# Double-buffered normalized rows, earlier router and logits steps, and a smaller DMA scratch in the fused Mamba and MoE kernel

A Trainium2 kernel in raw Bass, reviewed for correctness before it was run.

## The reference

~~~python
import numpy as np
import jax
import jax.numpy as jnp
def _softmax(x, axis=-1):
    return jax.nn.softmax(x, axis=axis)
def _gelu(x):
    return jax.nn.gelu(x, approximate=True)
def _silu(x):
    return jax.nn.silu(x)
def _sigmoid(x):
    return jax.nn.sigmoid(x)
def _layernorm(x, axis=-1, eps=1e-05):
    m = jnp.mean(x, axis=axis, keepdims=True)
    v = jnp.var(x, axis=axis, keepdims=True)
    return (x - m) / jnp.sqrt(v + eps)
def _scatter_add(tgt, idx, src, axis=0):
    return tgt.at[idx].add(src)
def _segment_sum(src, seg, n):
    return jax.ops.segment_sum(src, seg, n)
kernel_name = 'mk_prb_d1_jaxref_r8_3e673c'
def setup_inputs(seed: int=0):
    np.random.seed(seed)
    _w = jnp.asarray
    def _L0_attn_setup():
        import jax, jax.numpy as jnp
        from jax import lax
        import numpy as np
        D_MODEL, D_STATE, D_CONV, EXPAND = (128, 16, 4, 2)
        D_INNER = EXPAND * D_MODEL
        DT_RANK = (D_MODEL + 15) // 16
        B, L = (2, 256)
        def layernorm(x, g, b, eps=1e-05):
            mu = jnp.mean(x, -1, keepdims=True)
            var = jnp.mean((x - mu) ** 2, -1, keepdims=True)
            return (x - mu) * lax.rsqrt(var + eps) * g + b
        def mamba(x, in_w, conv_w, conv_b, x_w, dt_w, dt_b, A_log, Dp, out_w):
            Bb, Ll, _ = x.shape
            xz = x @ in_w.T
            xi, z = jnp.split(xz, 2, axis=-1)
            xc = jnp.transpose(xi, (0, 2, 1))
            xc = lax.conv_general_dilated(xc, conv_w[:, None, :], (1,), [(D_CONV - 1, 0)], dimension_numbers=('NCH', 'OIH', 'NCH'), feature_group_count=D_INNER)
            xc = xc + conv_b[None, :, None]
            xi = jax.nn.silu(jnp.transpose(xc, (0, 2, 1)))
            dbc = xi @ x_w.T
            dt, Bm, Cm = jnp.split(dbc, [DT_RANK, DT_RANK + D_STATE], axis=-1)
            delta = jax.nn.softplus(dt @ dt_w.T + dt_b)
            A = -jnp.exp(A_log)
            def step(h, inp):
                d_t, B_t, C_t, u_t = inp
                dA = jnp.exp(d_t[..., None] * A)
                h = h * dA + (d_t * u_t)[..., None] * B_t[:, None, :]
                y = jnp.einsum('bdn,bn->bd', h, C_t)
                return (h, y)
            h0 = jnp.zeros((Bb, D_INNER, D_STATE), x.dtype)
            _, ys = lax.scan(step, h0, (jnp.swapaxes(delta, 0, 1), jnp.swapaxes(Bm, 0, 1), jnp.swapaxes(Cm, 0, 1), jnp.swapaxes(xi, 0, 1)))
            y = jnp.swapaxes(ys, 0, 1) + xi * Dp
            y = y * jax.nn.silu(z)
            return y @ out_w.T
        key = jax.random.key(seed)
        ks = jax.random.split(key, 20)
        s = lambda fan: 1.0 / np.sqrt(fan)
        def mamba_params(k):
            kk = jax.random.split(k, 8)
            return dict(in_w=jax.random.normal(kk[0], (2 * D_INNER, D_MODEL)) * s(D_MODEL), conv_w=jax.random.normal(kk[1], (D_INNER, D_CONV)) * s(D_CONV), conv_b=jnp.zeros((D_INNER,)), x_w=jax.random.normal(kk[2], (DT_RANK + 2 * D_STATE, D_INNER)) * s(D_INNER), dt_w=jax.random.normal(kk[3], (D_INNER, DT_RANK)) * s(DT_RANK), dt_b=jax.random.normal(kk[4], (D_INNER,)) * 0.1, A_log=jnp.log(jnp.arange(1, D_STATE + 1, dtype=jnp.float32))[None, :] * jnp.ones((D_INNER, 1)), D=jnp.ones((D_INNER,)), out_w=jax.random.normal(kk[5], (D_MODEL, D_INNER)) * s(D_INNER))
        f = mamba_params(ks[1])
        b = mamba_params(ks[2])
        inp = {'x': jax.random.normal(ks[0], (B, L, D_MODEL)), 'ln_g': jnp.ones((D_MODEL,)), 'ln_b': jnp.zeros((D_MODEL,)), 'combine_w': jax.random.normal(ks[3], (D_MODEL, 2 * D_MODEL)) * s(2 * D_MODEL), 'combine_b': jnp.zeros((D_MODEL,))}
        for name, p in (('f', f), ('b', b)):
            for k2, v in p.items():
                inp[f'{name}_{k2}'] = v
        return inp
    _L0_attn_in = _L0_attn_setup()
    def _L0_ffn_setup():
        import jax, jax.numpy as jnp
        import numpy as np
        S, B, H, I, E = (64, 2, 128, 352, 8)
        key = jax.random.key(seed)
        ks = jax.random.split(key, 5)
        return {'hidden_states': jax.random.normal(ks[0], (S, B, H), dtype=jnp.float32), 'router_w': jax.random.normal(ks[1], (E, H), dtype=jnp.float32) * 0.02, 'gate_w': jax.random.normal(ks[2], (E, I, H), dtype=jnp.float32) * 0.02, 'up_w': jax.random.normal(ks[3], (E, I, H), dtype=jnp.float32) * 0.02, 'down_w': jax.random.normal(ks[4], (E, H, I), dtype=jnp.float32) * 0.02}
    _L0_ffn_in = _L0_ffn_setup()
    _d = {'L0_attn_x': _L0_attn_in['x'], 'L0_attn_ln_g': _L0_attn_in['ln_g'], 'L0_attn_ln_b': _L0_attn_in['ln_b'], 'L0_attn_combine_w': _L0_attn_in['combine_w'], 'L0_attn_combine_b': _L0_attn_in['combine_b'], 'L0_attn_f_in_w': _L0_attn_in['f_in_w'], 'L0_attn_f_conv_w': _L0_attn_in['f_conv_w'], 'L0_attn_f_conv_b': _L0_attn_in['f_conv_b'], 'L0_attn_f_x_w': _L0_attn_in['f_x_w'], 'L0_attn_f_dt_w': _L0_attn_in['f_dt_w'], 'L0_attn_f_dt_b': _L0_attn_in['f_dt_b'], 'L0_attn_f_A_log': _L0_attn_in['f_A_log'], 'L0_attn_f_D': _L0_attn_in['f_D'], 'L0_attn_f_out_w': _L0_attn_in['f_out_w'], 'L0_attn_b_in_w': _L0_attn_in['b_in_w'], 'L0_attn_b_conv_w': _L0_attn_in['b_conv_w'], 'L0_attn_b_conv_b': _L0_attn_in['b_conv_b'], 'L0_attn_b_x_w': _L0_attn_in['b_x_w'], 'L0_attn_b_dt_w': _L0_attn_in['b_dt_w'], 'L0_attn_b_dt_b': _L0_attn_in['b_dt_b'], 'L0_attn_b_A_log': _L0_attn_in['b_A_log'], 'L0_attn_b_D': _L0_attn_in['b_D'], 'L0_attn_b_out_w': _L0_attn_in['b_out_w'], 'L0_ffn_router_w': _L0_ffn_in['router_w'], 'L0_ffn_gate_w': _L0_ffn_in['gate_w'], 'L0_ffn_up_w': _L0_ffn_in['up_w'], 'L0_ffn_down_w': _L0_ffn_in['down_w']}
    _x0 = _d['L0_attn_x']
    _d['L0_attn_x'] = jax.random.normal(jax.random.fold_in(jax.random.key(seed), 1), (8, 512, 128), dtype=_x0.dtype)
    del _x0
    return _d
def reference(L0_attn_x, L0_attn_ln_g, L0_attn_ln_b, L0_attn_combine_w, L0_attn_combine_b, L0_attn_f_in_w, L0_attn_f_conv_w, L0_attn_f_conv_b, L0_attn_f_x_w, L0_attn_f_dt_w, L0_attn_f_dt_b, L0_attn_f_A_log, L0_attn_f_D, L0_attn_f_out_w, L0_attn_b_in_w, L0_attn_b_conv_w, L0_attn_b_conv_b, L0_attn_b_x_w, L0_attn_b_dt_w, L0_attn_b_dt_b, L0_attn_b_A_log, L0_attn_b_D, L0_attn_b_out_w, L0_ffn_router_w, L0_ffn_gate_w, L0_ffn_up_w, L0_ffn_down_w):
    def _L0_attn_ref(x, ln_g, ln_b, combine_w, combine_b, f_in_w, f_conv_w, f_conv_b, f_x_w, f_dt_w, f_dt_b, f_A_log, f_D, f_out_w, b_in_w, b_conv_w, b_conv_b, b_x_w, b_dt_w, b_dt_b, b_A_log, b_D, b_out_w):
        import jax, jax.numpy as jnp
        from jax import lax
        import numpy as np
        D_MODEL, D_STATE, D_CONV, EXPAND = (128, 16, 4, 2)
        D_INNER = EXPAND * D_MODEL
        DT_RANK = (D_MODEL + 15) // 16
        B, L = (2, 256)
        def layernorm(x, g, b, eps=1e-05):
            mu = jnp.mean(x, -1, keepdims=True)
            var = jnp.mean((x - mu) ** 2, -1, keepdims=True)
            return (x - mu) * lax.rsqrt(var + eps) * g + b
        def mamba(x, in_w, conv_w, conv_b, x_w, dt_w, dt_b, A_log, Dp, out_w):
            Bb, Ll, _ = x.shape
            xz = x @ in_w.T
            xi, z = jnp.split(xz, 2, axis=-1)
            xc = jnp.transpose(xi, (0, 2, 1))
            xc = lax.conv_general_dilated(xc, conv_w[:, None, :], (1,), [(D_CONV - 1, 0)], dimension_numbers=('NCH', 'OIH', 'NCH'), feature_group_count=D_INNER)
            xc = xc + conv_b[None, :, None]
            xi = jax.nn.silu(jnp.transpose(xc, (0, 2, 1)))
            dbc = xi @ x_w.T
            dt, Bm, Cm = jnp.split(dbc, [DT_RANK, DT_RANK + D_STATE], axis=-1)
            delta = jax.nn.softplus(dt @ dt_w.T + dt_b)
            A = -jnp.exp(A_log)
            def step(h, inp):
                d_t, B_t, C_t, u_t = inp
                dA = jnp.exp(d_t[..., None] * A)
                h = h * dA + (d_t * u_t)[..., None] * B_t[:, None, :]
                y = jnp.einsum('bdn,bn->bd', h, C_t)
                return (h, y)
            h0 = jnp.zeros((Bb, D_INNER, D_STATE), x.dtype)
            _, ys = lax.scan(step, h0, (jnp.swapaxes(delta, 0, 1), jnp.swapaxes(Bm, 0, 1), jnp.swapaxes(Cm, 0, 1), jnp.swapaxes(xi, 0, 1)))
            y = jnp.swapaxes(ys, 0, 1) + xi * Dp
            y = y * jax.nn.silu(z)
            return y @ out_w.T
        residual = x
        xn = layernorm(x, ln_g, ln_b)
        out_f = mamba(xn, f_in_w, f_conv_w, f_conv_b, f_x_w, f_dt_w, f_dt_b, f_A_log, f_D, f_out_w)
        out_b = mamba(xn[:, ::-1], b_in_w, b_conv_w, b_conv_b, b_x_w, b_dt_w, b_dt_b, b_A_log, b_D, b_out_w)[:, ::-1]
        out = jnp.concatenate([out_f, out_b], axis=-1) @ combine_w.T + combine_b
        return out + residual
    def _L0_ffn_ref(hidden_states, router_w, gate_w, up_w, down_w):
        import jax, jax.numpy as jnp
        import numpy as np
        S, B, H, I, E = (64, 2, 128, 352, 8)
        router_logits = jnp.einsum('sbh,eh->sbe', hidden_states, router_w)
        routing_indices = jnp.argmax(router_logits, axis=-1)
        out = jnp.zeros_like(hidden_states)
        for e in range(E):
            mask = (routing_indices == e)[..., None]
            xe = jnp.where(mask, hidden_states, 0.0)
            g = jnp.einsum('sbh,ih->sbi', xe, gate_w[e])
            u = jnp.einsum('sbh,ih->sbi', xe, up_w[e])
            ye = jnp.einsum('sbi,hi->sbh', jax.nn.silu(g) * u, down_w[e])
            out = out + jnp.where(mask, ye, 0.0)
        return out
    x = L0_attn_x
    xn = _layernorm(x, axis=-1)
    x = x + _L0_attn_ref(xn, L0_attn_ln_g, L0_attn_ln_b, L0_attn_combine_w, L0_attn_combine_b, L0_attn_f_in_w, L0_attn_f_conv_w, L0_attn_f_conv_b, L0_attn_f_x_w, L0_attn_f_dt_w, L0_attn_f_dt_b, L0_attn_f_A_log, L0_attn_f_D, L0_attn_f_out_w, L0_attn_b_in_w, L0_attn_b_conv_w, L0_attn_b_conv_b, L0_attn_b_x_w, L0_attn_b_dt_w, L0_attn_b_dt_b, L0_attn_b_A_log, L0_attn_b_D, L0_attn_b_out_w) + _L0_ffn_ref(xn, L0_ffn_router_w, L0_ffn_gate_w, L0_ffn_up_w, L0_ffn_down_w)
    return x
_drawn_inputs = setup_inputs
def setup_inputs(seed=0):
    import zlib
    import numpy as np
    out = dict(_drawn_inputs(seed))
    spreads = {'L0_attn_ln_g': (1.0, 0.2),
     'L0_attn_ln_b': (0.0, 0.367),
     'L0_attn_combine_b': (0.0, 0.596),
     'L0_attn_f_conv_b': (0.0, 0.7),
     'L0_attn_f_D': (1.0, 0.573),
     'L0_attn_b_conv_b': (0.0, 0.688),
     'L0_attn_b_D': (1.0, 0.6)}
    factors = {'L0_attn_f_dt_b': 13.412,
     'L0_attn_b_dt_b': 13.769,
     'L0_ffn_router_w': 8.0,
     'L0_ffn_gate_w': 8.0,
     'L0_ffn_up_w': 8.0,
     'L0_ffn_down_w': 8.0,
     'L0_attn_f_A_log': 6.144,
     'L0_attn_b_A_log': 4.557}
    for name, (base, spread) in spreads.items():
        noise = np.random.default_rng([zlib.crc32(name.encode()), seed]).standard_normal(out[name].shape)
        drawn = base * np.exp(spread * noise) if base else spread * noise
        out[name] = jnp.asarray(drawn.astype(out[name].dtype))
    for name, factor in factors.items():
        out[name] = (out[name] * factor).astype(out[name].dtype)
    return out
~~~

## The kernel before

This version passed the check below.

Parts that the change does not touch are left out, as marked.

~~~python
import concourse.bass as bass
from concourse import mybir
from contextlib import ExitStack
F32 = mybir.dt.float32
I32 = mybir.dt.int32
U32 = mybir.dt.uint32
ALU = mybir.AluOpType
ACT = mybir.ActivationFunctionType
AX_X = mybir.AxisListType.X
P = 128
NB, L, H = 8, 512, 128
KB = L // P
NBLK = NB * KB
DI, DS, DR, NTAP = 256, 16, 8, 4
NDBC = DR + 2 * DS
G, DD = 4, 32
R = DS // G
J = DI // DD
RH = 2
NSTEP = J * R // RH
UNITS = 2 * NB
E, IF, IFP = 8, 352, 384
NCH = IFP // P
NTILE = NBLK + E - 1
EPS = 1e-5
LAST = UNITS * NSTEP
NP, NR = 3, 5
NA, NH = 4, 13
LEAD = 2
LATE = 2
CLEAR = 3
WARM, WARM_PAUSE = 16, 4
GATHER_ORDER = (0, 1, 2, 3, 6, 4, 5, 7)
NW, ND = 2, 2
SILU_SET, EXP_SET = "silu_and_others", "natural_log_exp_and_others"
GATE_ON_DVE = (3, 4, 5, 2 * UNITS - 1)
C_ON_DVE = (41, 56, 180, 217, 226, LAST - 1)
C_ID, C_TRI, C_SEL, C_IOTA, C_THR, C_NOTFIRST, C_TILE = 0, 128, 256, 288, 296, 328, 584
C_SPREAD = C_TILE + NTILE
C_END = C_SPREAD + 4 * P
NCOL = 14
def front_step(v, even, odd):
    return NSTEP * v + (odd if v % 2 and v > 1 else even)
def fronts(m, even, odd):
    return [v for v in range(1, UNITS) if front_step(v, even, odd) == m]
def turns(m, k):
    return [b for b in range(1, NB) if NSTEP * 2 * b + k == m]
def ln_step(c, part):
    return (1, 3, 6, 9, 13, 15, 18, 21)[c] + (-3, 0, 2, 3, 3, 4, 5)[part]
def norms(m, part):
    return [c for c in range(NB) if ln_step(c, part) == m]
def routers(m):
    return [c for c in range(NB) if ln_step(c, 5) // 2 * 2 + 1 == m]
R0 = ln_step(NB - 1, 6) + 1
F0 = R0 + 29
G0 = F0 + 7 * NTILE // 2 + 14
def tiles_at(m, k, more=0):
    return [n for n in range(NTILE + more) if F0 + 7 * n // 2 + k == m]
def gates_at(m, k):
    return [n for n in tiles_at(m, k) if n % 2 or n == NTILE - 1]
def gather_step(b):
    return G0 + 4 * GATHER_ORDER.index(b)
def gathers(m, k):
    return [b for b in range(NB) if gather_step(b) + k == m]
def out_step(b, k):
    s0 = NSTEP * (2 * b + 1)
    if b < NB - 1:
        return s0 + NSTEP + (11, 11, 12, 12, 10, 13, 13, 12)[k]
    return s0 + (8, 9, 17, 21, 4, 22, 25, 17)[k]
STEPS = max(LAST + 6, out_step(NB - 1, 6) + 1, gather_step(NB - 1) + 10)
# ... lines 71 to 80 left out
def mamba_moe_kernel(nc, x, in_wT, conv_wT, x_wT, dt_wT, A_log, out_w, comb_wT, comb_b,
                     col_vectors, router_wT, gate_up, down, consts, out):
    ctx = ExitStack()
    with ctx:
        def sb(name, shape, dt=F32):
            return ctx.enter_context(nc.sbuf_tensor(name, shape, dt))
        def sem(name):
            return ctx.enter_context(nc.semaphore(name))
        def sems(name, n):
            return [sem(f"{name}{i}") for i in range(n)]
        def dram(name, shape, dt=F32):
            return nc.dram_tensor(name, shape, dt, kind="Internal").ap()
        xn_d = dram("xn_scratch", (NBLK * P, H))
        attn_d = dram("attn_scratch", (NBLK * P, H))
        sorted_d = dram("sorted_tokens", (NTILE * P, H))
        ffn_d = dram("sorted_ffn", (NTILE * P, H))
        dbc_d = dram("dbc_scratch", (2, NDBC, L))
        def by_batch(t, b):
            return t.rearrange("(b k p) h -> b p k h", b=NB, p=P)[b]
        cst = sb("cst", [P, C_END])
        ones = sb("ones", [P, P])
        w_in = sb("w_in", [P, 2, NTAP + 1, DI])
        w_x = sb("w_x", [P, 2, 2, NDBC])
        w_dt = sb("w_dt", [DR, 2, DI])
        diag_D = sb("diag_D", [P, 4, P])
        w_out = sb("w_out", [P, 2, 2, H])
        cols = sb("cols", [P, 16])
        A_sb = sb("A_sb", [P, 2, J, R])
        rw = sb("rw", [P, E])
        comb_bias = sb("comb_bias", [1, H])
        xn = sb("xn", [P, KB, H])
        xn2 = sb("xn2", [P, KB, H])
        stats = sb("stats", [P, (NB - 1) * KB, 6])
        moments = sb("moments", [P, NB, KB, 2])
        rstd = sb("rstd", [P, NB, 2, KB])
        shift = sb("shift", [P, NB, 2, KB])
        xnT = sb("xnT", [P, L])
        xpad = sb("xpad", [P, L + 6])
        xi = sb("xi", [P, 2, 2, L])
        tmpA = sb("tmpA", [P, 2, L])
        tmpB = sb("tmpB", [P, 2, L])
        du = sb("du", [P, 3, L])
        zs = sb("zs", [P, 2, 2, L])
        dbc = tmpB[0:NDBC, 1, :]
        delta_rep = sb("delta_rep", [P, NR, L])
        B_rep = sb("B_rep", [P, 2, R, L])
        C_rep = sb("C_rep", [P, 2, R, L])
        dA = sb("dA", [P, NA, RH * L + 1])
        hs = sb("hs", [P, NH, RH * L])
        yg = sb("yg", [P, 2, 2, L])
        x_in = sb("x_in", [P, KB, H])
        root1 = sb("root1", [P, NB, KB])
        gu_w = sb("gu_w", [P, NW, 2, IFP])
        dn_w = sb("dn_w", [P, ND, NCH, H])
        xs = sb("xs", [P, 2, H])
        xsT = sb("xsT", [P, 2, P])
        th_f = sb("th_f", [P, 3, IFP])
        up_f = sb("up_f", [P, 2, IFP])
        ys = sb("ys", [P, 2, H])
        attn_in = sb("attn_in", [P, 2, KB, H])
        xin = attn_in
        late_in = (xn[:, :, :], attn_in[:, 0, :, :])
        logits = sb("logits", [P, NBLK, E])
        pos_u = sb("pos_u", [P, NBLK], U32)
        ej_i = sb("ej_i", [P, NTILE], I32)
        small = sb("small", [P, 64])
        def bank(name):
            return ctx.enter_context(nc.psum_tensor(name, [P, 512], F32))
        Y, F, M = bank("y"), bank("front"), bank("moe")
        in_b = ctx.enter_context(nc.psum_tensor("in_b", [P, R + 1, L], F32))
        ident = cst[:, C_ID:C_ID + P]
        tri = cst[:, C_TRI:C_TRI + P]
        sel = cst[:, C_SEL:C_SEL + DD]
        def spread(j):
            return cst[:, C_SPREAD + j % 4 * P:C_SPREAD + (j % 4 + 1) * P]
        cwb = C_rep[:, 1, :, :].rearrange("p b c -> p (b c)").rearrange("p (d k c) -> p d k c", d=2, k=NTAP)
        inw_t = B_rep[:, 1, :, :].rearrange("p b c -> p (b c)")[:, 0:2 * 2 * DI].rearrange("p (d c) -> p d c", d=2)
# ... lines 158 to 165 left out
        def rows_of(b):
            return gu_w[:, b % 2, :, :].rearrange("p a c -> p (a c)")[:, 0:KB * H].rearrange("p (k h) -> p k h", h=H)
        def scratch(i, n=NBLK * E):
            return gu_w[:, i // 3, :, :].rearrange("p a b -> p (a b)")[:, (i % 3) * 256:(i % 3) * 256 + n]
        in_front, in_back, in_w, in_out, in_all_x = sem("in_front"), sem("in_back"), sem("in_w"), sem("in_out"), sem("in_all_x")
        in_x = sems("in_x", 2)
        out_xn = sem("out_xn")
        in_again = sem("in_again")
        out_dbc = sem("out_dbc")
# ... lines 175 to 184 left out
        in_late = sems("in_late", LATE)
        pe_wout, pe_xn_turned, pe_logits, pe_x_turned = sem("pe_wout"), sem("pe_xn_turned"), sem("pe_logits"), sem("pe_x_turned")
        pe_in, pe_z, pe_dbc, pe_dt = sem("pe_in"), sem("pe_z"), sem("pe_dbc"), sem("pe_dt")
        pe_skip, pe_first, pe_du, pe_y, pe_out = sem("pe_skip"), sem("pe_first"), sem("pe_du"), sem("pe_y"), sem("pe_out")
        pe_base, pe_late, pe_fin = sem("pe_base"), sem("pe_late"), sem("pe_fin")
        pe_route, pe_xs, pe_gate, pe_up, pe_down = sem("pe_route"), sem("pe_xs"), sem("pe_gate"), sem("pe_up"), sem("pe_down")
        act_xnT, act_logits, act_xpad = sem("act_xnT"), sem("act_logits"), sem("act_xpad")
        act_rstd, act_xn, act_xn2 = sem("act_rstd"), sem("act_xn"), sem("act_xn2")
        act_xin, act_xi, act_z, act_zs = sem("act_xin"), sem("act_xi"), sem("act_z"), sem("act_zs")
        act_dbc, act_dt, act_abs = sem("act_dbc"), sem("act_dt"), sem("act_abs")
# ... lines 195 to 197 left out
        act_xsT, act_ys = sem("act_xsT"), sem("act_ys")
        act_route, act_fin = sem("act_route"), sem("act_fin")
        act_y, act_up, act_out = sem("act_y"), sem("act_up"), sem("act_out")
        dve_const, dve_win, dve_diag, dve_wout = sem("dve_const"), sem("dve_win"), sem("dve_diag"), sem("dve_wout")
# ... lines 202 to 208 left out
        N_ONE, N_POS, N_TILE_EXPERT = 5, 19, 21
# ... lines 210 to 240 left out
        def sync_program(e):
            e.dma_start(xin[:, 0, :, :], by_batch(x, 0)).then_inc(in_x[0], 16)
            n = NTAP * DI
            flat_cwb = cwb.rearrange("p d k c -> p (d k c)")
            e.dma_start(ident, consts[:, C_ID:C_ID + P]).then_inc(in_front, 16)
            e.dma_start(inw_t[:, 0, :], in_wT[:, 0, :]).then_inc(in_front, 16)
            e.dma_start(flat_cwb[:, 0:n], conv_wT[0:n].unsqueeze(0).broadcast_to([P, n])).then_inc(in_front, 16)
            e.dma_start(cols[:, 0:NCOL], col_vectors).then_inc(in_front, 16)
            e.dma_start(w_x[:, :, :, :], x_wT).then_inc(in_w, 16)
            e.dma_start(w_dt[:, :, :], dt_wT).then_inc(in_w, 16)
            e.dma_start(A_sb[:, :, :, :], A_log).then_inc(in_w, 16)
            e.dma_start(x_rest, x[KB * P:, :].rearrange("(n p) h -> p n h", p=P)).then_inc(in_all_x, 16)
            e.dma_start(cst[:, P:], consts[:, P:]).then_inc(in_back, 16)
            e.dma_start(outw_t, out_w).then_inc(in_out, 16)
            e.dma_start(combw_t, comb_wT).then_inc(in_out, 16)
            e.dma_start(rw[:, :], router_wT).then_inc(in_out, 16)
            e.dma_start(comb_bias[:, :], comb_b).then_inc(in_out, 16)
            e.dma_start(inw_t[:, 1, :], in_wT[:, 1, :]).then_inc(in_back, 16)
            e.dma_start(flat_cwb[:, n:], conv_wT[n:].unsqueeze(0).broadcast_to([P, n])).then_inc(in_back, 16)
            def store_norm(c):
                e.wait_ge(act_xn, c + 1)
                e.dma_start(by_batch(xn_d, c), xn[:, :, :]).then_inc(out_xn, 16)
            def load_again(b):
                e.wait_ge(pe_x_turned, b)
                e.dma_start(xn2[:, :, :], by_batch(x, b)).then_inc(in_again, 16)
            def store_dbc(v):
                e.wait_ge(act_dbc, v + 1)
                if v >= 2:
                    wait_bc(e, v - 2)
                e.dma_start(dbc_d[v % 2], dbc).then_inc(out_dbc, 16)
            def load_bc(v):
                k = v % 2
                e.wait_ge(out_dbc, 16 * (v + 1))
                if v == 1:
                    e.wait_ge(pool_win, 2)
                if v >= 2:
                    e.wait_ge(dve_mult, NSTEP * (v - 1))
                    wait_c(e, NSTEP * (v - 1) - 1)
                if v == 0:
                    for h in range(2):
                        e.dma_start(B_rep[:, 0, RH * h:RH * h + RH, :].rearrange("p r t -> p (r t)"),
                                    dbc_d[0, DR:DR + DS, :].rearrange("(g r) t -> g (r t)", g=G)
                                    [:, h * RH * L:(h + 1) * RH * L].unsqueeze(0).broadcast_to([DD, G, RH * L])
                                    ).then_inc(in_half[h], 16)
                for dst, row in ((B_rep, DR), (C_rep, DR + DS))[0 if v else 1:]:
                    e.dma_start(dst[:, k, :, :].rearrange("p r t -> p (r t)"),
                                dbc_d[k, row:row + DS, :].rearrange("(g r) t -> g (r t)", g=G)
                                .unsqueeze(0).broadcast_to([DD, G, R * L])).then_inc(in_bc[k], 16)
            def load_pair(v, p):
                q = 4 * v + p
                wait_delta(e, v, p // 2)
                for j in range(2):
# ... lines 293 to 295 left out
                    e.dma_start(delta_rep[:, (2 * q + j) % NR, :], tmpA[c:c + DD, p // 2, :]
                                .unsqueeze(1).broadcast_to([DD, G, L])).then_inc(in_pair[q % NP], 16)
            store_dbc(0)
            load_bc(0)
# ... lines 300 to 309 left out
            for m in range(STEPS):
                u, s = divmod(m, NSTEP)
                for c in norms(m, 0):
                    if c >= 1:
                        if c >= 2:
                            e.wait_ge(act_xn, c - 1)
                        if c == 2:
                            e.wait_ge(act_xn2, 1)
                        e.dma_start(xin[:, c % 2, :, :], by_batch(x, c)).then_inc(in_x[c % 2], 16)
                if CLEAR <= m and KB * (m - CLEAR) < NTILE:
                    clear_sorted(KB * (m - CLEAR))
# ... lines 321 to 332 left out
                if s == 2 and u < UNITS:
                    load_pair(u, 3)
                for c in norms(m, 2):
                    store_norm(c)
                for b in range(NB):
                    if NSTEP * (2 * b + 1) + (NSTEP - 2 if b < NB - 1 else -2) == m:
                        if b >= 1:
                            e.wait_ge(pe_base, b)
                        e.dma_start(x_in[:, :, :], by_batch(x, b)).then_inc(in_base, 16)
                for b in range(NB):
                    if out_step(b, 6) == m:
                        e.wait_ge(act_out, b + 1)
                        dst = out if b >= NB - LATE else attn_d
                        e.dma_start(by_batch(dst, b), xnT[:, :].rearrange("p (k h) -> p k h", k=KB)).then_inc(out_attn, 16)
                for c in range(NB):
                    if R0 + 5 + 20 * c // 8 == m:
                        e.wait_ge(out_xn, 16 * (c + 1))
                        if c >= 2:
                            e.wait_ge(out_sort[c % 2], 64 * (c // 2))
                        e.wait_ge(act_xn, NB)
                        e.dma_start(attn_in[:, c % 2, :, :], by_batch(xn_d, c)).then_inc(in_sort[c % 2], 16)
                for n in tiles_at(m, 0):
                    if n == 0:
# ... lines 356 to 376 left out
                for b in gathers(m, 5):
                    if b < NB - LATE:
                        e.wait_ge(act_fin, b + 1)
                        e.dma_start(by_batch(out, b), attn_in[:, b % 2, :, :]).then_inc(out_fin[b % 2], 16)
                for b in gathers(m, 0):
                    if b < NB - LATE:
                        e.wait_ge(out_attn, 16 * (b + 1))
                        if b >= 2:
                            e.wait_ge(out_fin[b % 2], 16 * (b // 2))
                        else:
                            e.wait_ge(out_sort[b % 2], 256)
                        e.dma_start(attn_in[:, b % 2, :, :], by_batch(attn_d, b)).then_inc(in_attn[b % 2], 16)
            e.wait_ge(out_attn, 16 * NB)
            for k in range(2):
                e.wait_ge(out_fin[k], 16 * (NB - LATE) // 2)
        def tensor_program(e):
            def turn_xn(c):
                e.wait_ge(act_xn, c + 1)
                if c == 0:
                    e.wait_ge(act_z, 2)
                else:
                    e.wait_ge(act_logits, c)
                for k in range(KB):
                    i = e.transpose(M[:, k * P:(k + 1) * P], xn[:, k, :], ident)
                i.then_inc(pe_xn_turned, 1)
            def router(c):
                e.wait_ge(act_xnT, c + 1)
                for k in range(KB):
                    i = e.matmul(M[:, k * E:(k + 1) * E], xnT[:, k * P:(k + 1) * P], rw[:, :], start=True, stop=True)
                i.then_inc(pe_logits, 1)
            def turn_x(b):
                e.wait_ge(act_xn2, b + 1)
                if b == 0:
                    e.wait_ge(dve_xn2, 1)
                    e.wait_ge(in_front, 64)
                else:
                    e.wait_ge(act_z, 2 * (2 * b - 1) + 2)
                    if b >= 2:
                        e.wait_ge(act_out, b - 1)
                for k in range(KB):
                    i = e.transpose(F[:, k * P:(k + 1) * P], xn2[:, k, :], ident)
                i.then_inc(pe_x_turned, 1)
            def in_proj(v, h, part):
                b, d = divmod(v, 2)
                if part:
                    pass
                elif h and not v:
# ... lines 424 to 430 left out
                elif v:
                    if v == 1:
                        e.wait_ge(pool_win, 2)
                    e.wait_ge(act_z, 2 * (v - 1) + 2)
                for k in range(2 * part, 2 * part + 2):
                    at = k if d == 0 else 2 * (NTAP - 1) - k
                    i = e.matmul((M if v == 0 and h else F)[:, :], w_in[:, d, k, h * P:(h + 1) * P], xpad[:, at:at + L],
                                 start=(k == 0), stop=(k == NTAP - 1))
                if part:
                    i.then_inc(pe_in, 1)
            def z_proj(v, h):
# ... lines 442 to 511 left out
            def residual_mm(b):
                e.wait_ge(act_base, b + 1)
                e.matmul(F[:, :], ident, x_in[:, :, :].rearrange("p k h -> p (k h)"),
                         start=False, stop=False, skip_group_check=True).then_inc(pe_base, 1)
            def experts_mm(b):
                e.wait_ge(in_late[b - (NB - LATE)], 64)
                e.matmul(F[:, :], ident, late_in[b - (NB - LATE)].rearrange("p k h -> p (k h)"),
                         start=False, stop=False, skip_group_check=True).then_inc(pe_late, 1)
            def final_mm(b):
                if b:
# ... lines 522 to 528 left out
                e.matmul(M[:, :], ident, rows_of(b).rearrange("p k h -> p (k h)"),
                         start=False, stop=True).then_inc(pe_fin, 1)
            def out_mm(b, q):
                wait_gated(e, 4 * b + q)
# ... lines 533 to 560 left out
            for m in range(STEPS):
# ... lines 562 to 595 left out
                for n in tiles_at(m, 8):
# ... lines 597 to 607 left out
                    if n + 1 < NTILE:
                        e.wait_ge(in_xs[(n + 1) % 2], 16 * ((n + 1) // 2 + 1))
                        e.transpose(M[:, IFP:IFP + P], xs[:, (n + 1) % 2, :], ident).then_inc(pe_xs, 1)
                for c in norms(m, 4):
                    turn_xn(c)
                for n in tiles_at(m, 10, 2):
# ... lines 614 to 641 left out
                        residual_mm(b)
                for v in fronts(m, -8, -8):
                    z_proj(v, 0)
                for v in fronts(m, -7, -7):
                    z_proj(v, 1)
                for b in range(NB):
                    if b >= NB - LATE and out_step(b, 7) == m:
                        experts_mm(b)
                    for q in range(4):
                        if out_step(b, q) == m:
                            out_mm(b, q)
                for v in fronts(m, -10, -11):
                    dt_proj(v, 0)
                for v in fronts(m, -9, -9):
                    dt_proj(v, 1)
                for c in routers(m):
                    router(c)
                if m == R0 + 3:
                    e.wait_ge(dve_route, N_ONE)
                    e.matmul(M[:, 0:256], tri, scratch(0), start=True, stop=True)
                    e.matmul(M[:, 256:512], ones[:, :], scratch(0), start=True, stop=True).then_inc(pe_route, 1)
                if m == F0 + 5:
                    e.wait_ge(dve_route, N_TILE_EXPERT)
                    e.wait_ge(in_xs[0], 16)
                    e.transpose(M[:, IFP:IFP + P], xs[:, 0, :], ident).then_inc(pe_xs, 1)
                for rh in range(RH):
                    if m == LAST + 0 + rh:
                        sum_states(UNITS - 1, 1, rh, (0, 1), False)
                for w in range(2):
                    if m == LAST + 2 + 2 * w:
                        for rh in range(RH):
                            sum_states(UNITS - 1, 1, rh, (2 + w,), w)
        def scalar_program(e):
            def inverse_root(first, n):
                e.wait_ge(dve_norm, 4 * min(first, 1) + 4)
                r = rstd[:, first:first + n, :, :].rearrange("p c i k -> p (c i k)")
                e.activation(r, r, ACT.Ln).then_inc(act_rstd, 1)
                e.wait_ge(act_rstd, 2 * min(first, 1) + 1)
                e.activation(r, r, ACT.Exp, scale=-0.5).then_inc(act_rstd, 1)
            def normalize(dst, src, c, i, done, n=KB):
                for k in range(n):
                    o = e.activation(dst[:, k, :], src[:, k, :], ACT.Identity, scale=rstd[:, c, i, k:k + 1],
                                     bias=shift[:, c, i, k:k + 1])
                o.then_inc(done, 1)
            def norm_one(c):
                e.wait_ge(dve_shift, min(c, 1) + 1)
                e.wait_ge(in_x[c % 2], 16 * (c // 2 + 1))
                if c:
                    e.wait_ge(out_xn, 16 * c)
                    e.wait_ge(pe_xn_turned, c)
                normalize(xn, xin[:, c % 2, :, :], c, 0, act_xn)
            def residual(b):
                if b == 0:
                    e.wait_ge(act_rstd, 4)
                    e.wait_ge(dve_shift, 2)
                    e.activation(root1[:, :, :], rstd[:, :, 0, :], ACT.Identity, bias=1.0).then_inc(act_root1, 1)
                    e.wait_ge(act_root1, 1)
                e.wait_ge(in_base, 16 * (b + 1))
                for k in range(KB):
                    o = e.activation(x_in[:, k, :], x_in[:, k, :], ACT.Identity, scale=root1[:, b, k:k + 1],
                                     bias=shift[:, b, 0, k:k + 1])
                o.then_inc(act_base, 1)
            def norm_two(b):
                e.wait_ge(dve_shift, min(b, 1) + 1)
                if b == 0:
                    e.wait_ge(in_x[0], 16)
                else:
                    e.wait_ge(in_again, 16 * b)
                normalize(xn2, xn2 if b else xin[:, 0, :, :], b, 1, act_xn2, KB if b else 2)
            def turned_xn(c):
                e.wait_ge(pe_xn_turned, c + 1)
                e.copy(xnT[:, :], M[:, :]).then_inc(act_xnT, 1)
            def keep_logits(c):
                e.wait_ge(pe_logits, c + 1)
                e.copy(logits[:, c * KB:(c + 1) * KB, :].rearrange("p k e -> p (k e)"),
                       M[:, 0:KB * E]).then_inc(act_logits, 1)
            def turned_x(b):
                e.wait_ge(pe_x_turned, b + 1)
# ... lines 720 to 735 left out
            def keep_z(v, h):
                e.wait_ge(pe_z, 2 * v + h + 1)
                if v >= 2:
                    wait_gated(e, 2 * (v - 2) + h)
                e.copy(zs[:, v % 2, h, :], (M if v == 0 and h else F)[:, :]).then_inc(act_z, 1)
            def silu(v):
                if v < UNITS:
# ... lines 743 to 748 left out
            def dbc_out(v):
                e.wait_ge(pe_dbc, v + 1)
                if v >= 1:
                    wait_delta(e, v - 1, 1)
                e.copy(dbc, F[0:NDBC, :]).then_inc(act_dbc, 1)
            def dt_out(v, h):
                e.wait_ge(pe_dt, 2 * v + h + 1)
# ... lines 756 to 775 left out
            def next_y(i):
                u, h = divmod(i, 2)
                e.wait_ge(pe_y, 2 * i + 2)
                if u >= 2:
                    e.wait_ge(pe_out, i - 3)
                e.copy(yg[:, u % 2, h, :], Y[:, :]).then_inc(act_y, 1)
            def decay(m):
                u, s = divmod(m, NSTEP)
# ... lines 784 to 821 left out
            for j in range(2):
                e.wait_ge(pe_first, j + 1)
                e.copy(delta_rep[:, j, :], (F, M)[j][:, :]).then_inc(act_first, 1)
                if j == 0:
                    for m in range(2):
                        decay(m)
                    softplus(0, 1)
            for m in range(2, LEAD):
                decay(m)
            for m in range(STEPS):
                for v in fronts(m, -14, -14):
                    keep_xi(v, 0)
                for v in fronts(m, -10, -11):
                    dbc_out(v)
                for v in fronts(m, -8, -8):
                    dt_out(v, 1)
                for v in fronts(m, -7, -7):
                    keep_z(v, 0)
                for v in fronts(m, -9, -9):
                    dt_out(v, 0)
                for n in tiles_at(m, 11, 2):
                    if n < NTILE:
                        e.wait_ge(pe_up, n + 1)
                        if n == 0:
                            e.wait_ge(out_clear, 160)
                        if n >= 2:
                            e.wait_ge(pool_acted, n - 1)
                        e.copy(up_f[:, n % 2, :], M[:, 0:IFP]).then_inc(act_up, 1)
                    if n >= 2:
                        e.wait_ge(pe_down, n - 1)
                        if n >= 4:
                            e.wait_ge(out_ys[n % 2], 16 * ((n - 2) // 2))
                        e.copy(ys[:, n % 2, :], M[:, IFP:IFP + H]).then_inc(act_ys, 1)
                for b in range(NB):
                    if out_step(b, 4) - 1 == m:
# ... lines 857 to 863 left out
                for n in tiles_at(m, 9):
# ... lines 865 to 871 left out
                    else:
                        e.copy(th_f[:, n % 3, :], M[:, 0:IFP]).then_inc(act_gate, 1)
                    if n + 1 < NTILE:
                        if n >= 1:
                            e.wait_ge(pe_up, n)
                        e.copy(xsT[:, (n + 1) % 2, :], M[:, IFP:IFP + P]).then_inc(act_xsT, 1)
                    if n % 2:
                        e.wait_ge(act_gate, n + 1)
                        t = th_f[:, (n - 1) % 3, :]
                        e.activation(t, t, ACT.Silu).then_inc(act_thf, 2)
                for c in norms(m, 5):
                    turned_xn(c)
                for v in range(1, UNITS + 1):
                    if front_step(v, -12, -12) == m:
                        table(SILU_SET)
                        silu(v)
                if m + LEAD < LAST:
                    table(EXP_SET)
                    decay(m + LEAD)
                if m == 0:
                    keep_z(0, 0)
                    keep_z(0, 1)
                for c in norms(m, 6):
                    keep_logits(c)
                if m == R0 - 1:
                    e.wait_ge(act_logits, NB)
                    e.copy(M[:, 0:256], logits[:, :, :].rearrange("p k e -> p (k e)")).then_inc(act_route, 1)
                    e.copy(M[:, 256:512].rearrange("p (k e) -> p k e", e=E),
                           cst[:, C_IOTA:C_IOTA + E].unsqueeze(1).broadcast_to([P, NBLK, E])).then_inc(act_route, 1)
                for c in norms(m, 1):
                    norm_one(c)
                for b in gathers(m, 7):
                    if b < NB - LATE:
                        e.wait_ge(pe_fin, b + 1)
                        e.copy(attn_in[:, b % 2, :, :].rearrange("p k h -> p (k h)"), M[:, :]).then_inc(act_fin, 1)
                for v in fronts(m, -8, -9):
                    table(EXP_SET)
                    softplus(v, 0)
                if m % 8 == 6 and m >= 8:
                    if m // 8 - 1 not in GATE_ON_DVE:
                        next_y(m // 8 - 1)
                for b in range(NB):
                    if out_step(b, 5) == m:
                        e.wait_ge(pe_out, 4 * b + 4)
                        if b == 0:
                            e.wait_ge(pe_logits, NB)
                        else:
                            e.wait_ge(out_attn, 16 * b)
                        e.copy(xnT[:, :], F[:, :]).then_inc(act_out, 1)
                if m == F0 + 6:
                    e.wait_ge(pe_xs, 1)
                    e.copy(xsT[:, 0, :], M[:, IFP:IFP + P]).then_inc(act_xsT, 1)
                for b in turns(m, -20):
                    norm_two(b)
# ... lines 926 to 928 left out
        def vector_program(e):
# ... lines 930 to 992 left out
            def gate(i):
# ... lines 994 to 998 left out
                e.tensor_tensor(yg[:, u % 2, h, :], Y[:, :], zs[:, u % 2, h, :], ALU.mult).then_inc(dve_gated, 1)
            def route(part):
                one, val, pref, tmp = (scratch(i) for i in range(4))
                rank, cum = M[:, 0:256], M[:, 256:512]
# ... lines 1003 to 1006 left out
                if part == 0:
                    e.wait_ge(act_logits, NB)
                    e.tensor_reduce(best, logits[:, :, :], AX_X, ALU.max).then_inc(dve_route, 1)
                elif part == 1:
                    e.wait_ge(dve_route, 1)
                    e.wait_ge(act_route, 2)
                    e.tensor_tensor(val.rearrange(ke, e=E), rank.rearrange(ke, e=E),
                                    best.unsqueeze(2).broadcast_to([P, NBLK, E]), ALU.is_ge).then_inc(dve_route, 1)
                elif part == 2:
                    e.wait_ge(dve_route, 2)
# ... lines 1017 to 1021 left out
                elif part == 4:
                    e.wait_ge(dve_route, 4)
                    e.tensor_tensor(one.rearrange("p (e k) -> p k e", e=E), rank.rearrange(ke, e=E),
                                    low.unsqueeze(2).broadcast_to([P, NBLK, E]), ALU.is_equal).then_inc(dve_route, 1)
                elif part == 7:
                    e.wait_ge(pe_route, 1)
# ... lines 1028 to 1090 left out
            for i in range(4):
                e.tensor_scalar(diag_D[:, i, :], ident, cols[:, 8 + i:9 + i], None, ALU.mult).then_inc(dve_diag, 1)
            e.wait_ge(in_all_x, 16)
            moments_of(1, NB - 1, x_rest, 4)
# ... lines 1095 to 1117 left out
        def gpsimd_program(e):
# ... lines 1119 to 1133 left out
            for m in range(STEPS):
                u, s = divmod(m, NSTEP)
                for b in gathers(m, 2):
# ... lines 1137 to 1143 left out
                    elif i == 0:
                        e.wait_ge(out_xn, 16 * NB)
                        e.wait_ge(pe_xn_turned, NB)
                    else:
                        e.wait_ge(out_fin[0], 16 * (NB - LATE) // 2)
# ... lines 1149 to 1181 left out
                for c in range(NB):
                    for k in range(KB):
                        if R0 + 6 + (20 * c + 5 * k) // 8 == m:
                            if k == 0:
                                e.wait_ge(in_sort[c % 2], 16 * (c // 2 + 1))
# ... lines 1187 to 1189 left out
                            e.indirect_dma_start(
                                out=sorted_d, out_offset=bass.IndirectOffsetOnAxis(
                                    ap=pos_u[:, c * KB + k:c * KB + k + 1], axis=0),
                                in_=attn_in[:, c % 2, k, :], in_offset=None).then_inc(out_sort[c % 2], 16)
        block = ctx.enter_context(nc.Block())
        block.sync(sync_program)
# ... lines 1196 to 1199 left out
def shape_constants():
# ... lines 1201 to 1204 left out
    c[:, C_SEL:C_SEL + DD] = np.repeat(np.eye(DD), G, axis=0)
    c[:, C_IOTA:C_IOTA + E] = np.arange(E)
    c[:, C_THR:C_THR + NBLK] = P * np.arange(NBLK)
    c[:, C_NOTFIRST:C_NOTFIRST + E * NBLK] = np.tile(np.arange(NBLK) > 0, E)
    c[:, C_TILE:C_TILE + NTILE] = np.arange(NTILE)
    c[:, C_SPREAD:C_SPREAD + 4 * P] = np.repeat(np.eye(P), G, axis=1)
    return c
def kernel(**inputs):
    import numpy as np
    import concourse.bacc as bacc
    from concourse.bass_utils import run_bass_kernel_spmd
    a = {k: np.asarray(v) for k, v in inputs.items()}
# ... lines 1217 to 1225 left out
    arrays = {
        "x": a["L0_attn_x"].reshape(NBLK * P, H),
        "in_wT": both("in_w", lambda w: w.T).transpose(1, 0, 2),
        "conv_wT": both("conv_w", lambda w: w.T).reshape(2 * NTAP * DI),
        "x_wT": both("x_w", lambda w: w.T.reshape(2, P, NDBC).transpose(1, 0, 2)).transpose(1, 0, 2, 3),
        "dt_wT": both("dt_w", lambda w: w.T).transpose(1, 0, 2),
        "A_log": both("A_log", lambda w: w.reshape(J, DD, G, R).transpose(1, 2, 0, 3).reshape(P, J, R))
        .transpose(1, 0, 2, 3),
        "out_w": both("out_w", lambda w: w).transpose(1, 0, 2),
        "comb_wT": a["L0_attn_combine_w"].T.reshape(2, P, H).transpose(1, 0, 2),
        "comb_b": a["L0_attn_combine_b"].reshape(1, H),
        "col_vectors": np.concatenate(
            [both(n, halves).transpose(1, 0, 2).reshape(P, 4) for n in ("conv_b", "dt_b", "D")]
            + [a["L0_attn_ln_g"].reshape(P, 1), a["L0_attn_ln_b"].reshape(P, 1)], axis=1),
        "router_wT": a["L0_ffn_router_w"].T,
        "gate_up": gate_up.reshape(E, P, 2 * IFP),
        "down": down.reshape(E, NCH, P, H).transpose(0, 2, 1, 3).reshape(E, P, NCH * H),
        "consts": shape_constants(),
    }
    nc = bacc.Bacc("TRN2", target_bir_lowering=False, num_devices=1)
    fed, args = {}, []
    for name, v in arrays.items():
        v = np.ascontiguousarray(v)
        fed["in_" + name] = v
        args.append(nc.dram_tensor("in_" + name, v.shape, mybir.dt.from_np(v.dtype), kind="ExternalInput").ap())
    out = nc.dram_tensor("out_0", (NBLK * P, H), F32, kind="ExternalOutput").ap()
    mamba_moe_kernel(nc, *args, out)
    r = run_bass_kernel_spmd(nc, [fed], core_ids=[0])
    return r.results[0]["out_0"].reshape(NB, L, H)
~~~

## The change

The change takes stalls out of the normalization and router chain that runs beside the scan. `xn` gets two slots, so the Scalar engine can normalize batch c while batch c-1 is still being stored and transposed. Batch 0 starts one step earlier, each router matmul runs in the step of its `turned_xn`, and `keep_logits` moves ahead of `keep_z` and what follows it in the Scalar engine's step. The extra 2 KiB per partition comes from cutting the dynamic DMA scratch to 4096 bytes.

~~~diff
--- before.py
+++ after.py
@@ -45,13 +45,11 @@
     return [v for v in range(1, UNITS) if front_step(v, even, odd) == m]
 def turns(m, k):
     return [b for b in range(1, NB) if NSTEP * 2 * b + k == m]
 def ln_step(c, part):
-    return (1, 3, 6, 9, 13, 15, 18, 21)[c] + (-3, 0, 2, 3, 3, 4, 5)[part]
+    return (0, 3, 6, 9, 13, 15, 18, 21)[c] + (-3, 0, 2, 3, 3, 4, 5)[part]
 def norms(m, part):
     return [c for c in range(NB) if ln_step(c, part) == m]
-def routers(m):
-    return [c for c in range(NB) if ln_step(c, 5) // 2 * 2 + 1 == m]
 R0 = ln_step(NB - 1, 6) + 1
 F0 = R0 + 29
 G0 = F0 + 7 * NTILE // 2 + 14
 def tiles_at(m, k, more=0):
@@ -107,9 +105,9 @@
         cols = sb("cols", [P, 16])
         A_sb = sb("A_sb", [P, 2, J, R])
         rw = sb("rw", [P, E])
         comb_bias = sb("comb_bias", [1, H])
-        xn = sb("xn", [P, KB, H])
+        xn = sb("xn", [P, 2, KB, H])
         xn2 = sb("xn2", [P, KB, H])
         stats = sb("stats", [P, (NB - 1) * KB, 6])
         moments = sb("moments", [P, NB, KB, 2])
         rstd = sb("rstd", [P, NB, 2, KB])
@@ -138,9 +136,9 @@
         up_f = sb("up_f", [P, 2, IFP])
         ys = sb("ys", [P, 2, H])
         attn_in = sb("attn_in", [P, 2, KB, H])
         xin = attn_in
-        late_in = (xn[:, :, :], attn_in[:, 0, :, :])
+        late_in = (xn[:, 0, :, :], attn_in[:, 0, :, :])
         logits = sb("logits", [P, NBLK, E])
         pos_u = sb("pos_u", [P, NBLK], U32)
         ej_i = sb("ej_i", [P, NTILE], I32)
         small = sb("small", [P, 64])
@@ -258,9 +256,9 @@
             e.dma_start(inw_t[:, 1, :], in_wT[:, 1, :]).then_inc(in_back, 16)
             e.dma_start(flat_cwb[:, n:], conv_wT[n:].unsqueeze(0).broadcast_to([P, n])).then_inc(in_back, 16)
             def store_norm(c):
                 e.wait_ge(act_xn, c + 1)
-                e.dma_start(by_batch(xn_d, c), xn[:, :, :]).then_inc(out_xn, 16)
+                e.dma_start(by_batch(xn_d, c), xn[:, c % 2, :, :]).then_inc(out_xn, 16)
             def load_again(b):
                 e.wait_ge(pe_x_turned, b)
                 e.dma_start(xn2[:, :, :], by_batch(x, b)).then_inc(in_again, 16)
             def store_dbc(v):
@@ -396,9 +394,9 @@
                     e.wait_ge(act_z, 2)
                 else:
                     e.wait_ge(act_logits, c)
                 for k in range(KB):
-                    i = e.transpose(M[:, k * P:(k + 1) * P], xn[:, k, :], ident)
+                    i = e.transpose(M[:, k * P:(k + 1) * P], xn[:, c % 2, k, :], ident)
                 i.then_inc(pe_xn_turned, 1)
             def router(c):
                 e.wait_ge(act_xnT, c + 1)
                 for k in range(KB):
@@ -653,9 +651,9 @@
                 for v in fronts(m, -10, -11):
                     dt_proj(v, 0)
                 for v in fronts(m, -9, -9):
                     dt_proj(v, 1)
-                for c in routers(m):
+                for c in norms(m, 5):
                     router(c)
                 if m == R0 + 3:
                     e.wait_ge(dve_route, N_ONE)
                     e.matmul(M[:, 0:256], tri, scratch(0), start=True, stop=True)
@@ -685,12 +683,12 @@
                 o.then_inc(done, 1)
             def norm_one(c):
                 e.wait_ge(dve_shift, min(c, 1) + 1)
                 e.wait_ge(in_x[c % 2], 16 * (c // 2 + 1))
-                if c:
-                    e.wait_ge(out_xn, 16 * c)
-                    e.wait_ge(pe_xn_turned, c)
-                normalize(xn, xin[:, c % 2, :, :], c, 0, act_xn)
+                if c >= 2:
+                    e.wait_ge(out_xn, 16 * (c - 1))
+                    e.wait_ge(pe_xn_turned, c - 1)
+                normalize(xn[:, c % 2, :, :], xin[:, c % 2, :, :], c, 0, act_xn)
             def residual(b):
                 if b == 0:
                     e.wait_ge(act_rstd, 4)
                     e.wait_ge(dve_shift, 2)
@@ -834,8 +832,15 @@
                 for v in fronts(m, -10, -11):
                     dbc_out(v)
                 for v in fronts(m, -8, -8):
                     dt_out(v, 1)
+                for c in norms(m, 6):
+                    keep_logits(c)
+                if m == R0 - 1:
+                    e.wait_ge(act_logits, NB)
+                    e.copy(M[:, 0:256], logits[:, :, :].rearrange("p k e -> p (k e)")).then_inc(act_route, 1)
+                    e.copy(M[:, 256:512].rearrange("p (k e) -> p k e", e=E),
+                           cst[:, C_IOTA:C_IOTA + E].unsqueeze(1).broadcast_to([P, NBLK, E])).then_inc(act_route, 1)
                 for v in fronts(m, -7, -7):
                     keep_z(v, 0)
                 for v in fronts(m, -9, -9):
                     dt_out(v, 0)
@@ -890,15 +895,8 @@
                     decay(m + LEAD)
                 if m == 0:
                     keep_z(0, 0)
                     keep_z(0, 1)
-                for c in norms(m, 6):
-                    keep_logits(c)
-                if m == R0 - 1:
-                    e.wait_ge(act_logits, NB)
-                    e.copy(M[:, 0:256], logits[:, :, :].rearrange("p k e -> p (k e)")).then_inc(act_route, 1)
-                    e.copy(M[:, 256:512].rearrange("p (k e) -> p k e", e=E),
-                           cst[:, C_IOTA:C_IOTA + E].unsqueeze(1).broadcast_to([P, NBLK, E])).then_inc(act_route, 1)
                 for c in norms(m, 1):
                     norm_one(c)
                 for b in gathers(m, 7):
                     if b < NB - LATE:
@@ -1241,9 +1239,10 @@
         "gate_up": gate_up.reshape(E, P, 2 * IFP),
         "down": down.reshape(E, NCH, P, H).transpose(0, 2, 1, 3).reshape(E, P, NCH * H),
         "consts": shape_constants(),
     }
-    nc = bacc.Bacc("TRN2", target_bir_lowering=False, num_devices=1)
+    nc = bacc.Bacc("TRN2", target_bir_lowering=False, num_devices=1,
+                   dynamic_dma_scratch_size=4096)
     fed, args = {}, []
     for name, v in arrays.items():
         v = np.ascontiguousarray(v)
         fed["in_" + name] = v
~~~

## The check

The check is the build for the chip, then a run in the instruction-level simulator with its race detector on. The run must end, and the outputs must be finite and agree with the reference within bounds. The ways it can end:

A. it passes
B. a data race: two accesses to the same memory (SBUF, PSUM or DRAM) that nothing orders, a PSUM bank conflict among them
C. a semaphore race: a wait that different increments can meet, or an increment or clear that is not ordered with a wait and can change what the wait sees
D. deadlock or hang: instructions wait on each other for ever, whether the build finds the cycle, the simulator stops, or the run times out
E. NaN or inf turns up in an output or on the way
F. wrong values: finite, but they differ from the reference by more than the check allows
G. a read of memory that was never written or still holds another tile's data, or an access out of bounds
H. the build refuses the kernel: no space, an operand or instruction that the hardware rules do not allow, or a check of the builder such as low-precision accumulation
I. the chip stops the program with an error

## The review, before the run

**Most doubtful: `out_xn`, one semaphore for two slots.** In the old code `norm_one(c)` waited for `out_xn >= 16*c` before raising `act_xn` to c+1. `store_norm(c)` needs that value, so only one store was ever in flight.

Now `norm_one(1)` has no `out_xn` wait, and for c >= 2 the wait is `e.wait_ge(out_xn, 16 * (c - 1))`. Trace c = 2:
- Store 0 (sync step 2) reads `xn[:, 0]` and adds 16.
- Store 1 (sync step 5) needs only `act_xn >= 2`, which `norm_one(1)` raises without looking at store 0.
- `norm_one(2)` (Scalar step 6) waits for `out_xn >= 16` and then overwrites `xn[:, 0]`.

Nothing orders store 1 after store 0's completion, or after this wait. Eight increments from each store, or all sixteen from store 1, satisfy a wait meant for store 0. The same holds for every later c with stores c-2 and c-1.

The Trainium skill's DMA page says that a DMA's semaphore count is built from independent engine completions, that completion is not FIFO per issuing engine, and that each in-flight slot needs its own semaphore.

The sync program holds another wait on `out_xn`, `e.wait_ge(out_xn, 16 * (c + 1))` before it reloads `xn_d` from step R0+5. It relied on the same serial chain.

Much of the rest of the kernel uses one semaphore per slot for double-buffered traffic: `in_x[c % 2]`, `in_sort[c % 2]`, `out_sort[c % 2]`, `out_fin[b % 2]`, `out_ys[n % 2]`. Even the two B halves on one queue use `in_half[h]`. `out_xn` is one semaphore for two slots. In simulated time store 0 probably finishes long before store 1 starts, so values may be right; a detector that reasons on ordering should still object.

**Other users of `xn`.** `turn_xn`, `store_norm` and `norm_one` all index `c % 2`. PE reuse is covered by `pe_xn_turned >= c - 1`, and PE increments arrive in order. `late_in[0]` is slot 0, and its gather waits for `out_xn >= 16 * NB` and `pe_xn_turned >= NB`, both full totals. Safe.

**`xin`.** The load for c still waits for `act_xn >= c - 1`, so the earlier reader is done. Safe.

**M bank.** `turn_xn(c)` waits for `act_logits >= c`, or `act_z >= 2` for c = 0. `router` waits for `act_xnT`, `keep_logits` for `pe_logits`. The chain stays serial through M and `xnT`.

**Deadlock.** Routers now sit at PE steps 4, 7, 10, 13, 17, 19, 22, 25. `keep_logits` sits at Scalar steps 5, 8, 11, 14, 18, 20, 23, 26, always one step later. The tight case is c = 6. `keep_logits(6)` now precedes `dt_out(2, 0)` in Scalar step 23, but `router(6)` has moved from 23 to 22, ahead of `dt_proj(2, 1)`, so no cycle closes. `turn_xn(5)` and `keep_logits(4)` share step 18; moving the latter earlier only helps.

**Router weights.** `router` has no wait on `in_out`, which covers `rw`. It relies on an earlier PE wait that is not shown. `router(0)` moves from step 5 to 4, so a first wait placed between those two points would expose `rw`. This is a smaller risk.

**Route copies.** They move within Scalar step 26, still behind `act_logits >= NB`. The iota constants were loaded long before. Safe.

**Space.** The visible SBUF tensors total about 214,016 bytes per partition, over the about 208 KiB left by a 16 KiB scratch and under the about 220 KiB left by 4 KiB. The shown indirect DMAs move 128 rows each, so the smaller ring looks sufficient, though that is unproven here.

**Numerics.** No arithmetic changes.

A 21%, B 11%, C 55%, D 4%, E 1%, F 2%, G 2%, H 3%, I 1%
Forecast: C

## The result

The version failed with a semaphore race.

~~~text
SemaphoreRace: Activation (I-4894) waits for semaphore $107 out_xn >= 80, which can be met by SP (I-136) (incremented it to 80) and also by SP (I-143) (incremented it to 96): on hardware the wait may pass after either.
~~~

## The repair

A later version passed the same check. Against the failing version:

~~~diff
--- before.py
+++ after.py
@@ -161,19 +161,19 @@
             return cols[:, 2 * d + h:2 * d + h + 1]
         def dt_bias(d, h):
             return cols[:, 4 + 2 * d + h:5 + 2 * d + h]
         def rows_of(b):
             return gu_w[:, b % 2, :, :].rearrange("p a c -> p (a c)")[:, 0:KB * H].rearrange("p (k h) -> p k h", h=H)
         def scratch(i, n=NBLK * E):
             return gu_w[:, i // 3, :, :].rearrange("p a b -> p (a b)")[:, (i % 3) * 256:(i % 3) * 256 + n]
         in_front, in_back, in_w, in_out, in_all_x = sem("in_front"), sem("in_back"), sem("in_w"), sem("in_out"), sem("in_all_x")
         in_x = sems("in_x", 2)
-        out_xn = sem("out_xn")
+        out_xn = sems("out_xn", 2)
         in_again = sem("in_again")
         out_dbc = sem("out_dbc")
         in_half, in_bc = sems("in_half", 2), sems("in_bc", 2)
         in_pair = sems("in_pair", NP)
         in_base, out_attn = sem("in_base"), sem("out_attn")
         out_clear = sem("out_clear")
         in_sort, out_sort = sems("in_sort", 2), sems("out_sort", 2)
         in_xs = sems("in_xs", 2)
         in_expert, in_down = sems("in_expert", NW), sems("in_down", ND)
@@ -251,19 +251,19 @@
             e.dma_start(cst[:, P:], consts[:, P:]).then_inc(in_back, 16)
             e.dma_start(outw_t, out_w).then_inc(in_out, 16)
             e.dma_start(combw_t, comb_wT).then_inc(in_out, 16)
             e.dma_start(rw[:, :], router_wT).then_inc(in_out, 16)
             e.dma_start(comb_bias[:, :], comb_b).then_inc(in_out, 16)
             e.dma_start(inw_t[:, 1, :], in_wT[:, 1, :]).then_inc(in_back, 16)
             e.dma_start(flat_cwb[:, n:], conv_wT[n:].unsqueeze(0).broadcast_to([P, n])).then_inc(in_back, 16)
             def store_norm(c):
                 e.wait_ge(act_xn, c + 1)
-                e.dma_start(by_batch(xn_d, c), xn[:, c % 2, :, :]).then_inc(out_xn, 16)
+                e.dma_start(by_batch(xn_d, c), xn[:, c % 2, :, :]).then_inc(out_xn[c % 2], 16)
             def load_again(b):
                 e.wait_ge(pe_x_turned, b)
                 e.dma_start(xn2[:, :, :], by_batch(x, b)).then_inc(in_again, 16)
             def store_dbc(v):
                 e.wait_ge(act_dbc, v + 1)
                 if v >= 2:
                     wait_bc(e, v - 2)
                 e.dma_start(dbc_d[v % 2], dbc).then_inc(out_dbc, 16)
             def load_bc(v):
@@ -338,19 +338,19 @@
                             e.wait_ge(pe_base, b)
                         e.dma_start(x_in[:, :, :], by_batch(x, b)).then_inc(in_base, 16)
                 for b in range(NB):
                     if out_step(b, 6) == m:
                         e.wait_ge(act_out, b + 1)
                         dst = out if b >= NB - LATE else attn_d
                         e.dma_start(by_batch(dst, b), xnT[:, :].rearrange("p (k h) -> p k h", k=KB)).then_inc(out_attn, 16)
                 for c in range(NB):
                     if R0 + 5 + 20 * c // 8 == m:
-                        e.wait_ge(out_xn, 16 * (c + 1))
+                        e.wait_ge(out_xn[c % 2], 16 * (c // 2 + 1))
                         if c >= 2:
                             e.wait_ge(out_sort[c % 2], 64 * (c // 2))
                         e.wait_ge(act_xn, NB)
                         e.dma_start(attn_in[:, c % 2, :, :], by_batch(xn_d, c)).then_inc(in_sort[c % 2], 16)
                 for n in tiles_at(m, 0):
                     if n == 0:
                         e.wait_ge(out_sort[0], 256)
                         e.wait_ge(out_sort[1], 256)
                         e.wait_ge(dve_route, N_TILE_EXPERT)
@@ -679,19 +679,19 @@
             def normalize(dst, src, c, i, done, n=KB):
                 for k in range(n):
                     o = e.activation(dst[:, k, :], src[:, k, :], ACT.Identity, scale=rstd[:, c, i, k:k + 1],
                                      bias=shift[:, c, i, k:k + 1])
                 o.then_inc(done, 1)
             def norm_one(c):
                 e.wait_ge(dve_shift, min(c, 1) + 1)
                 e.wait_ge(in_x[c % 2], 16 * (c // 2 + 1))
                 if c >= 2:
-                    e.wait_ge(out_xn, 16 * (c - 1))
+                    e.wait_ge(out_xn[c % 2], 16 * (c // 2))
                     e.wait_ge(pe_xn_turned, c - 1)
                 normalize(xn[:, c % 2, :, :], xin[:, c % 2, :, :], c, 0, act_xn)
             def residual(b):
                 if b == 0:
                     e.wait_ge(act_rstd, 4)
                     e.wait_ge(dve_shift, 2)
                     e.activation(root1[:, :, :], rstd[:, :, 0, :], ACT.Identity, bias=1.0).then_inc(act_root1, 1)
                     e.wait_ge(act_root1, 1)
                 e.wait_ge(in_base, 16 * (b + 1))
@@ -1134,19 +1134,20 @@
                 for b in gathers(m, 2):
                     i = b - (NB - LATE)
                     if b == 0:
                         e.wait_ge(out_ys[0], 16 * (NTILE + 1) // 2)
                         e.wait_ge(out_ys[1], 16 * (NTILE // 2))
                     if i < 0:
                         if b >= 2:
                             e.wait_ge(pe_fin, b - 1)
                     elif i == 0:
-                        e.wait_ge(out_xn, 16 * NB)
+                        for k in range(2):
+                            e.wait_ge(out_xn[k], 8 * NB)
                         e.wait_ge(pe_xn_turned, NB)
                     else:
                         e.wait_ge(out_fin[0], 16 * (NB - LATE) // 2)
                     for k in range(KB):
                         at = bass.IndirectOffsetOnAxis(ap=pos_u[:, b * KB + k:b * KB + k + 1], axis=0)
                         if i < 0:
                             e.indirect_dma_start(out=rows_of(b)[:, k, :], out_offset=None, in_=ffn_d,
                                                  in_offset=at).then_inc(in_gather[b % 2], 16)
                         else:
~~~

## Why

The fault is the combination of two `xn` slots and one completion semaphore. `store_norm(c)` issues `e.dma_start(by_batch(xn_d, c), xn[:, c % 2, :, :]).then_inc(out_xn, 16)` for both slots. `norm_one(c)` waits with `e.wait_ge(out_xn, 16 * (c - 1))`, meant as "store c-2, the last DMA to read this slot, is done".

Before the change, `norm_one(c)` waited for `out_xn >= 16 * c`, that is, for stores 0 to c-1. Store c needs `act_xn >= c + 1`, which that same `norm_one(c)` raises. At most one store was therefore in flight, and each count named one store. The change relaxed the wait by one store, so two stores can be in flight on one counter.

The numbers in the message can be counted out. `16 * (c - 1) = 80` gives c = 6, so the waiter is `norm_one(6)`. `store_norm` is the only code that increments `out_xn`, and it runs for c = 0 to 7 in order. The increment to 80 is the fifth store, c = 4, which reads slot 0. The increment to 96 is the sixth, c = 5, which reads slot 1.

In code order, store 4 stands in SP step 13 + 2 = 15 and store 5 in SP step 15 + 2 = 17. `norm_one(6)` stands in Activation step 18. Store 5 needs only `act_xn >= 6`, which `norm_one(5)` raises in Activation step 15 after waiting for `out_xn >= 64`. Nothing makes store 5 wait for store 4, or for the wait in `norm_one(6)`. Either increment can therefore meet `>= 80`, and the count no longer says that slot 0 has been read.

The repair makes `out_xn = sems("out_xn", 2)`, increments `out_xn[c % 2]`, and waits with `e.wait_ge(out_xn[c % 2], 16 * (c // 2))`. For c = 6 that is 48 on the first semaphore, which stores 0, 2 and 4 supply. Store 6 cannot be issued before `norm_one(6)` has passed that wait and raised `act_xn` to 7. Each semaphore again has at most one store in flight, so this is a cure and not a way to silence the check.

The other two edits follow from the split. The reload of `xn_d` waits for `16 * (c // 2 + 1)` on its own slot. The gpsimd wait becomes `8 * NB` = 64 on each semaphore, four stores of 16. The old total of 128 was a full count and already safe.

Every line of the repair concerns `out_xn`. The new `ln_step` start, the moved routers and `keep_logits`, the second `xn` slot and the 4096-byte scratch all stay in the version that passed, so none of them fails the check once the semaphore is split.

The evidence does not settle why the report names c = 6 and not c = 2, whose wait for 16 has the same form. One difference can be counted. The load of `xin` for c = 6 stands in SP step 18 - 3 = 15, ahead of store 4 in that step. For c = 2 to 5 and 7 the load stands after store c-2 (for c = 2, step 3 against step 2). `norm_one` also waits for that load, so the checker may draw an order from it. That is an inference and was not run.

## On a chip

Harm is possible on a chip: `norm_one(6)` could overwrite slot 0 while part of store 4 is still reading it, leaving rows of the wrong batch in `xn_d`. This rests on the Trainium skill's DMA page, which says that a count can be filled by early engine completions of a second DMA in flight on the same semaphore, and reports stale data from it on trn2. This kernel was not run on a chip, so how often it would strike is not shown.

## The review in hindsight

The review named the cause and chose the right letter. The step that decided it was comparing the old wait with the new one: the old wait kept "only one store" in flight, and in the new code "Nothing orders store 1 after store 0's completion, or after this wait." The kernel's habit of one semaphore per slot supported it.

Two details were loose. "Eight increments from each store, or all sixteen from store 1" overstates the second case. Both stores have the same 128-partition shape, and the DMA page says that an engine's increment lands only after that engine's earlier writes. All sixteen increments of store 1 would therefore imply that store 0 had landed. The dangerous case is the mixture.

"The same holds for every later c" was not checked against the SP order. The tool named the wait for 80, c = 6. That is the one batch whose load, in step 15, stands ahead of store c-2, as `ln_step` shows. Whether this is why the checker stopped there is not settled.

## What to carry to other kernels

When one buffer becomes two slots and two of its DMAs can then be in flight together, split the completion semaphore of its DMAs as well. In this kernel each partial count on the shared semaphore named one DMA because a single DMA could be in flight. For each relaxed wait, list the increments that can be outstanding at that moment; if two DMAs can supply a count short of their joint total, the count by itself does not say which finished. Then recount every other wait on that semaphore, including those in other engines' programs.
